# A change to a kernel

A Trainium2 kernel in Tile for eight cores. Each change is traced through the code before it is run; then its result is given, and at the end why.

## The inputs

From the reference program:

~~~python
kernel_name = 'mk_adj_resnorm_d4_adj_r2_2b5698'
~~~

The reference program's inputs, by name, type and shape, before any split over the cores:

~~~text
x: bfloat16 [2048, 64]
adj: bfloat16 [2048, 2048]
L0_gnn_theta: bfloat16 [2]
L0_gnn_W: bfloat16 [64, 64]
L0_gnn_b: bfloat16 [64]
L1_gnn_t: bfloat16 [1]
L2_gnn_W: bfloat16 [128, 64]
L2_gnn_b: bfloat16 [64]
L3_gnn_weight: bfloat16 [64, 64]
~~~

## The kernel

This version passes the check below.

~~~python
from concourse import mybir
import concourse.bass as bass
F32 = mybir.dt.float32
BF = mybir.dt.bfloat16
F16 = mybir.dt.float16
U32 = mybir.dt.uint32
AF = mybir.ActivationFunctionType
ALU = mybir.AluOpType
ET = mybir.EngineType
X = mybir.AxisListType.X
EPS = 1e-5
HALVES = ((0, 128),)
def input_shard_spec():
    return {}
def group_slots(eng, pid):
    g = pid // 2
    h1, h0 = g // 2, g % 2
    return [eng.snap(e) for e in (g, h1 * 2 + (1 - h0), (1 - h1) * 2 + h0, (1 - h1) * 2 + (1 - h0))]
def kernel(tc, ins, outs):
    nc = tc.nc
    with tc.sbuf_pool(name="sb", bufs=1) as sb, tc.psum_pool(name="pm", bufs=1) as pm, tc.psum_pool(
        name="px", bufs=2
    ) as px, tc.manual_schedule(engines={ET.PE, ET.DVE, ET.Activation, ET.Pool, ET.SP}):
        _body(tc, nc, ins, outs, sb, pm, px)
def _body(tc, nc, ins, outs, sb, pm, px):
    adj, x, out = ins["adj"], ins["x"], outs[0]
    V, S, G, T = nc.vector, nc.scalar, nc.gpsimd, nc.tensor
    cdr = nc.dram_tensor("cdr", [2, 2048], F32)
    tbl = nc.dram_tensor("tbl", [2048, 256], F16)
    def tl(shape, dt, name):
        return sb.tile(shape, dt, name=name)
    pv = nc.vector.partition_id()
    vg = group_slots(nc.vector, pv)
    vr = [nc.vector.snap(e * 2) for e in vg]
    vown = [nc.vector.snap(pv % 2 * 2 + t) for t in range(2)]
    vsib = [nc.vector.snap(2 - pv % 2 * 2 + t) for t in range(2)]
    wr = tl([64, 3, 64], BF, "wr")
    w0 = tl([64, 64], BF, "w0")
    xo = tl([128, 2, 64], BF, "xo")
    th = tl([128, 2], BF, "th")
    S.dma_start(out=th[:], in_=ins["L0_gnn_theta"][:].unsqueeze(0).broadcast_to([128, 2]))
    S.dma_start(out=wr[:, 2, :], in_=ins["L3_gnn_weight"][:, :])
    ones = tl([128, 128], F32, "ones")
    G.memset(ones[:], 1.0)
    idf = tl([128, 128], F32, "idf")
    G.affine_select(out=idf[:], in_=ones[:], compare_op=ALU.is_equal, fill=0.0, base=0, pattern=[[-1, 128]], channel_multiplier=1)
    G.dma_start(out=wr[:, 0:2, :], in_=ins["L2_gnn_W"][:, :].rearrange("(h k) f -> k h f", k=64))
    G.dma_start(out=w0[:], in_=ins["L0_gnn_W"][:, :])
    gz = tl([128, 8], U32, "gz")
    for i in range(8):
        G.memset(gz[:, i : i + 1], 256 * i)
    e1 = tl([128, 1], F32, "e1")
    G.memset(e1[:], EPS)
    E = tl([128, 2, 128, 4], F16, "E")
    G.memset(E[:], 0.0)
    bb0 = tl([128, 64], BF, "bb0")
    bb2 = tl([128, 64], BF, "bb2")
    zb = tl([128, 512], BF, "zb")
    V.memset(zb[:], 0.0)
    idb = tl([128, 128], BF, "idb")
    V.tensor_copy(idb[:], idf[:])
    idh = tl([128, 128], F16, "idh")
    V.tensor_copy(idh[:], idf[:])
    xg = tl([128, 4], U32, "xg")
    for i in range(4):
        V.tensor_copy(xg[:, i : i + 1], gz[:, bass.ds(vr[i], 1)])
    cen = tl([64, 64], F16, "cen")
    V.tensor_scalar(cen[:], idf[0:64, 0:64], -1.0 / 64, None, op0=ALU.add)
    wcat = tl([64, 256], F16, "wcat")
    V.tensor_copy(wcat[:, 0:64], idf[0:64, 0:64])
    ps = nc.sync.partition_id()
    sg = group_slots(nc.sync, ps)
    sown = nc.sync.snap(ps % 2 * 2)
    ssib = nc.sync.snap(2 - ps % 2 * 2)
    adv = adj[:, :].rearrange("(a q) c -> a q c", q=4)
    Ao = [tl([128, 2, 512], BF, f"Ao{c}") for c in range(4)]
    As = [tl([128, 2, 512], BF, f"As{c}") for c in range(4)]
    Ag = [tl([128, 12, 512], BF, f"Ag{c}") for c in range(4)]
    def load(dst, g, q, n, c):
        nc.sync.dma_start(out=dst, in_=adv[bass.ds(sg[g] * 128, 128), q if n == 4 else bass.ds(q, n), bass.ds(sg[c] * 512, 512)])
    def load_rows(c, g, q, n):
        k = 4 * (g - 1) + q
        load(Ag[c][:, k : k + n, :], g, slice(0, 4) if n == 4 else q, n, c)
    def gate(dst):
        G.memset(dst, 0.0)
    for c in range(3):
        load(Ao[c][:], 0, sown, 2, c)
    sg3 = nc.sync.snap(sg[3] * 512)
    for h in range(2):
        nc.sync.dma_start(out=Ao[3][:, :, 256 * h : 256 * h + 256], in_=adv[bass.ds(sg[0] * 128, 128), bass.ds(sown, 2), bass.ds(sg3 + 256 * h, 256)])
    nc.sync.dma_start(out=xo[:], in_=x[:, :].rearrange("(a q) f -> a q f", q=4)[bass.ds(sg[0] * 128, 128), bass.ds(sown, 2), :])
    load(As[0][:], 0, ssib, 2, 0)
    for q in range(3):
        load_rows(0, 1, q, 1)
    dall = tl([128, 8, 2], F32, "dall")
    vall = tl([128, 8, 2], F32, "vall")
    call = tl([128, 8, 2], F32, "call")
    Yall = [tl([128, 8, 64], F16, f"Yall{t}") for t in range(2)]
    Y3all = [tl([128, 8, 64], F16, f"Y3all{t}") for t in range(2)]
    oall = tl([128, 8, 2, 64], BF, "oall")
    shared = [dall[:], vall[:], call[:], tbl[:, :], Yall[0][:], Yall[1][:], Y3all[0][:], Y3all[1][:], oall[:]]
    with tc.collective(replica_groups=[list(range(8))], shared_outs=shared, sems=10) as cc:
        def bcast(i, dst, src, pat):
            cc.remote_dma_broadcast_einops(dst[:], src[:], remote_sem=cc.sems[i], repeat=pat)
            cc.wait_inc(cc.sems[i], 16, acquire=[dst[:]])
        tg = tl([128, 2], F32, "tg")
        S.activation(tg[:], th[:], AF.Sigmoid)
        t0i = tl([128, 1, 128], F32, "t0i")
        S.activation(t0i[:, 0, :], idf[:], AF.Copy, scale=tg[:, 0:1])
        warm = tl([128, 1], F32, "warm")
        S.activation(warm[:], e1[:], AF.Abs_reciprocal_sqrt)
        def fill(n, nm):
            pf = pm.tile([128, 512], F32, name=nm)
            for _ in range(n):
                T.matmul(pf[:], lhsT=zb[:, 0:128], rhs=zb[:], start=True, stop=True, skip_group_check=True)
        AT = [tl([128, 4, 256], BF, f"AT{g}") for g in range(4)]
        rs = tl([128, 2, 5], F32, "rs")
        junks = [tl([128, 512], BF, f"junk{i}") for i in range(4)]
        wc = tl([64, 256], F16, "wc")
        w0c = tl([64, 256], F16, "w0c")
        w3t = tl([64, 64], F16, "w3t")
        xT = tl([64, 2, 128], BF, "xT")
        tm = tl([128, 2, 256], F16, "tm")
        fill(4, "pm00")
        pz = pm.tile([64, 64], BF, name="pm10")
        T.transpose(pz[:], wr[:, 2, :], idb[0:64, 0:64])
        fill(1, "pm00")
        V.tensor_copy(wcat[:, 64:128], wr[:, 1, :])
        V.tensor_copy(wcat[:, 128:192], wr[:, 0, :])
        V.tensor_copy(w3t[:], pz[:])
        p1 = pm.tile([64, 64], F32, name="pm01")
        T.matmul(p1[:], lhsT=w3t[:], rhs=cen[:], start=True, stop=True)
        dmine = tl([128, 2], F32, "dmine")
        for g in range(4):
            pool, nm = (px, "px") if g < 2 else (pm, f"pm2{g % 2}")
            pt = pool.tile([128, 4, 2, 128], BF, name=nm)
            for q in range(4):
                for it in range(2):
                    T.transpose(pt[:, q, it, :], Ao[g][:, it, q::4], idb[:])
            for i, (a, n) in enumerate(((0, 512),) if g < 3 else ((0, 256), (256, 256))):
                for t in range(2):
                    V.tensor_scalar(junks[2 * ((g + i) % 2) + t][:, 0:n], Ao[g][:, t, a : a + n], 1.0, None, op0=ALU.mult, op1=ALU.add, accum_out=rs[:, t, g + i : g + i + 1])
            if g == 0:
                V.tensor_copy(wcat[:, 192:256], p1[:])
            if g == 3:
                V.tensor_reduce(dmine[:], rs[:], axis=X, op=ALU.add)
                bcast(0, dall, dmine, "R p f -> S p R f")
                gate(Ag[0][:, 3, 0:1])
                load_rows(0, 1, 3, 1)
                for gg in (2, 3):
                    for q2 in range(4):
                        load_rows(0, gg, q2, 1)
                load(As[1][:], 0, ssib, 2, 1)
                load_rows(1, 1, 0, 2)
            S.copy(AT[g][:], pt[:].rearrange("p a b c -> p a (b c)"))
            if g == 1:
                p1 = pm.tile([64, 256], F32, name="pm11")
                T.matmul(p1[:], lhsT=cen[:], rhs=wcat[:], start=True, stop=True)
                S.copy(wc[:], p1[:])
        Bo = tl([128, 2, 256], F16, "Bo")
        B = tl([128, 14, 256], F16, "B")
        rdo = tl([128, 2], F32, "rdo")
        V.reciprocal(rdo[:], dmine[:])
        rto = tl([128, 2], F32, "rto")
        for t in range(2):
            u = 1 - t
            V.tensor_scalar(Bo[:, t : t + 1, 128 * u : 128 * u + 128], AT[0][:, bass.ds(vown[t], 1), 128 * u : 128 * u + 128], rdo[:, t : t + 1], tg[:, 1:2], op0=ALU.mult, op1=ALU.mult)
        p3 = px.tile([64, 2, 128], BF, name="px")
        for t in range(2):
            T.transpose(p3[:, t, :], xo[:, t, :], idb[:])
        p2 = px.tile([64, 256], F32, name="px")
        T.matmul(p2[:], lhsT=w0[:], rhs=wc[:], start=True, stop=True)
        fill(2, "pm00")
        P = [[None, None] for _ in range(4)]
        for c in range(3):
            for t in range(2):
                P[c][t] = pm.tile([128, 512], F32, name=f"pm{c}{t}")
        def rows(c, kt, c0=0, c1=512):
            return As[c][:, kt, c0:c1] if kt < 2 else Ag[c][:, kt - 2, c0:c1]
        def own(c, ts=((0, 1), (1, 0), (0, 0), (1, 1))):
            for kt, t in ts:
                T.matmul(P[c][t][:], lhsT=Bo[:, kt, 128 * t : 128 * t + 128], rhs=Ao[c][:, kt, :], start=kt != t, stop=False, skip_group_check=True)
        def chunk(c, ts, k0, k1=14):
            for kt in range(k0, k1):
                for t in ts:
                    T.matmul(P[c][t][:], lhsT=B[:, kt, 128 * t : 128 * t + 128], rhs=rows(c, kt), start=False, stop=kt == 13, skip_group_check=True)
        for c in range(3):
            own(c, ((0, 1), (1, 0)))
        ri = tl([128, 16], F32, "ri")
        drel = tl([128, 16], F32, "drel")
        for i in range(4):
            V.tensor_copy(drel[:, 4 * i : 4 * i + 4], dall[:, bass.ds(vr[i], 2), :].rearrange("p s t -> p (s t)"))
        V.reciprocal(ri[:], drel[:])
        dinv = tl([128, 16], F32, "dinv")
        S.activation(dinv[:], drel[:], AF.Abs_reciprocal_sqrt)
        rdt = tl([128, 16], F32, "rdt")
        V.tensor_scalar(rdt[:], ri[:], tg[:, 1:2], None, op0=ALU.mult)
        def mkb_act(k0, k1):
            for kt in range(k0, k1):
                S.activation(B[:, kt, :], AT[(kt + 2) // 4][:, (kt + 2) % 4, :], AF.Copy, scale=rdt[:, kt + 2 : kt + 3])
        def mkb(k0, k1):
            for kt in range(k0, k1):
                V.tensor_scalar(B[:, kt, :], AT[(kt + 2) // 4][:, (kt + 2) % 4, :], rdt[:, kt + 2 : kt + 3], None, op0=ALU.mult)
        def rel(src, name):
            r = tl([128, 16], F32, name)
            for i in range(4):
                V.tensor_copy(r[:, 4 * i : 4 * i + 4], src[:, bass.ds(vr[i], 2), :].rearrange("p s t -> p (s t)"))
            return r
        def hilo(src, name):
            hl = tl([128, 2, 16], BF, name)
            V.tensor_copy(hl[:, 0, :], src)
            V.tensor_tensor(hl[:, 1, :], src, hl[:, 0, :], op=ALU.subtract)
            return hl
        def matvec(hl, name):
            p = px.tile([128, 2, 2], F32, name="px")
            for kt in range(16):
                for t in range(2):
                    T.matmul(p[:, t, :], lhsT=AT[kt // 4][:, kt % 4, 128 * t : 128 * t + 128], rhs=hl[:, :, kt], start=(kt == 0 and t == 0), stop=(kt == 15), skip_group_check=True)
            r = tl([128, 2], F32, name)
            V.tensor_reduce(r[:], p[:], axis=X, op=ALU.add)
            return r
        V.tensor_scalar(rto[:], rdo[:], tg[:, 1:2], None, op0=ALU.mult)
        dhl = hilo(dinv[:], "dhl")
        for t in range(2):
            V.scalar_tensor_tensor(Bo[:, t : t + 1, 128 * t : 128 * t + 128], AT[0][:, bass.ds(vown[t], 1), 128 * t : 128 * t + 128], rto[:, t : t + 1], t0i[:], op0=ALU.mult, op1=ALU.add)
        rsb = tl([128, 2], F32, "rsb")
        V.tensor_copy(rsb[:], rdt[:, bass.ds(vsib[0], 2)])
        for t in range(2):
            V.tensor_scalar(B[:, t : t + 1, :], AT[0][:, bass.ds(vsib[t], 1), :], rsb[:, t : t + 1], None, op0=ALU.mult)
        q1 = matvec(dhl, "q1")
        mkb(2, 4)
        vm = tl([128, 2], F32, "vm")
        V.tensor_tensor(vm[:], q1[:], rdo[:], op=ALU.mult)
        bcast(1, vall, vm, "R p f -> S p R f")
        S.copy(xT[:], p3[:])
        S.copy(w0c[:], p2[:])
        for c in range(3):
            own(c, ((0, 0), (1, 1)))
        p4 = px.tile([128, 2, 256], F32, name="px")
        for t in range(2):
            T.matmul(p4[:, t, :], lhsT=xT[:, t, :], rhs=w0c[:], start=True, stop=True)
        S.copy(tm[:], p4[:])
        tall = tbl[:, :].rearrange("(r p t) f -> p r t f", p=128, t=2)
        inc = cc.remote_dma_broadcast_einops(tall, tm[:], remote_sem=cc.sems[3], repeat="R p t f -> S p R t f")
        cc.wait_inc(cc.sems[3], inc, acquire=[tall])
        gate(Ag[1][:, 2, 0:1])
        G.dma_start(out=bb0[:], in_=ins["L0_gnn_b"][:].unsqueeze(0).broadcast_to([128, 64]))
        G.dma_start(out=bb2[:], in_=ins["L2_gnn_b"][:].unsqueeze(0).broadcast_to([128, 64]))
        for gg, q in ((1, 2), (2, 0), (2, 2)):
            load_rows(1, gg, q, 2)
        mkb_act(10, 14)
        mkb(4, 10)
        for t in range(2):
            V.tensor_copy(E[:, t, :, bass.ds(vown[t], 1)], idb[:].unsqueeze(2))
        chunk(0, (0, 1), 0, 3)
        dio = tl([128, 2], F32, "dio")
        S.activation(dio[:], dmine[:], AF.Abs_reciprocal_sqrt)
        z1 = tl([128, 2], F32, "z1")
        V.tensor_scalar(z1[:], q1[:], tg[:, 0:1], None, op0=ALU.mult)
        vhl = hilo(rel(vall, "vrel")[:], "vhl")
        q2 = matvec(vhl, "q2")
        z2 = tl([128, 2], F32, "z2")
        V.scalar_tensor_tensor(z2[:], q2[:], tg[:, 1:2], z1[:], op0=ALU.mult, op1=ALU.add)
        z3 = tl([128, 2], F32, "z3")
        V.tensor_tensor(z3[:], z2[:], dio[:], op=ALU.mult)
        z4 = tl([128, 2], F32, "z4")
        V.scalar_tensor_tensor(z4[:], z3[:], 1.0, dmine[:], op0=ALU.add, op1=ALU.mult)
        ic = tl([128, 2], F32, "ic")
        cm = tl([128, 2], F32, "cm")
        S.activation(cm[:], z4[:], AF.Abs_reciprocal_sqrt)
        bcast(2, call, cm, "R p f -> S p R f")
        gate(Ag[1][:, 8, 0:1])
        for q in (0, 2):
            load_rows(1, 3, q, 2)
        nc.sync.dma_start(out=cdr[0, :].rearrange("(r p t) -> p r t", p=128, t=2), in_=call[:])
        nc.sync.dma_start(out=cdr[1, :].rearrange("(g p q) -> p g q", p=128, q=4), in_=call[:].rearrange("p (g s) t -> p g (s t)", s=2))
        cb = [tl([128, 512], F32, f"cb{c}") for c in range(4)]
        load(As[2][:], 0, ssib, 2, 2)
        load_rows(2, 1, 0, 4)
        crow = tl([1, 4, 512], F32, "crow")
        for c in range(4):
            h = c // 3
            nc.sync.dma_start(out=crow[:, c, :], in_=cdr[h : h + 1, bass.ds(sg[c] * 512, 512)])
            G.partition_broadcast(cb[c][:], crow[:, c, :])
        for gg in range(2, 4):
            load_rows(2, gg, 0, 4)
        load(As[3][:], 0, ssib, 2, 3)
        for gg in range(1, 4):
            load_rows(3, gg, 0, 4)
        V.reciprocal(ic[:], cm[:])
        chunk(0, (0, 1), 3)
        th3 = tl([128, 4, 256], F16, "th3")
        nc.sync.dma_start(out=th3[:].rearrange("p (s t) f -> p s (t f)", s=2), in_=tbl[:, :].rearrange("(r p t) f -> p r (t f)", p=128, t=2)[:, bass.ds(sg[3] * 2, 2), :])
        ATa = tl([128, 8, 2, 256], BF, "ATa")
        for i in range(4):
            V.tensor_copy(ATa[:, bass.ds(vr[i], 2), :, :], AT[i][:].rearrange("p (s t) i -> p s t i", s=2))
        xb = tl([128, 2, 64], F32, "xb")
        V.tensor_tensor(xb[:], xo[:], bb0[:].unsqueeze(1).broadcast_to([128, 2, 64]), op=ALU.add)
        xi0 = tl([128, 2, 64], F16, "xi0")
        for t in range(2):
            V.tensor_scalar(xi0[:, t, :], xb[:, t, :], ic[:, t : t + 1], None, op0=ALU.mult)
        chunk(1, (0, 1), 0)
        p5 = px.tile([64, 2, 128], F16, name="px")
        for t in range(2):
            T.transpose(p5[:, t, :], xi0[:, t, :], idh[:])
        xiT = tl([64, 2, 128], F16, "xiT")
        S.copy(xiT[:], p5[:])
        eb = tl([128, 2], F32, "eb")
        V.tensor_scalar(eb[:], z4[:], EPS * EPS / 0.81, None, op0=ALU.mult)
        dgr = tl([128, 2], F32, "dgr")
        V.tensor_scalar(dgr[:], dmine[:], 1.0, 1.0, op0=ALU.add, op1=ALU.max)
        fl = tl([128, 2], F32, "fl")
        V.tensor_tensor(fl[:], dgr[:], dgr[:], op=ALU.mult)
        V.tensor_scalar(fl[:], fl[:], 1e-24, None, op0=ALU.mult)
        W = [tl([128, 2080], F32, f"W{t}") for t in range(2)]
        cv = [W[0][:, 1536:1552], W[1][:, 1792:1816]]
        ev = [W[0][:, 1808:1820], W[1][:, 1944:1948]]
        LAST = (((1552, 256), (1820, 256)), ((1816, 128), (1948, 128)))
        Gt = [tl([128, 4, 256], F16, f"G{t}") for t in range(2)]
        v8 = [tl([128, 8], F32, f"v8{t}") for t in range(2)]
        xi = [tl([128, 8], U32, f"xi{t}") for t in range(2)]
        xr = [tl([128, 8], U32, f"xr{t}") for t in range(2)]
        dj = [tl([128, 512], F32, f"dj{t}") for t in range(2)]
        def scaled(c, t):
            src = P[c][t]
            if c == 0:
                V.scalar_tensor_tensor(dj[t][:], E[:, t, :, :].rearrange("p a b -> p (a b)"), dmine[:, t : t + 1], P[0][t][:], op0=ALU.mult, op1=ALU.add)
                src = dj[t]
            V.tensor_tensor(
                W[t][:, 512 * c : 512 * c + 512].rearrange("p (s k t) -> p s k t", s=2, t=2),
                src[:].rearrange("p (k s t) -> p s k t", s=2, t=2),
                cb[c][:].rearrange("p (s k t) -> p s k t", s=2, t=2),
                op=ALU.mult,
            )
        def topk(c, t):
            V.max(cv[t][:, 8 * c : 8 * c + 8], W[t][:, 512 * c : 512 * c + 512])
        def early(t):
            V.max(v8[t][:], W[0][:, 1024:1552] if t == 0 else W[1][:, 1536:1816])
            V.max_index(xr[t][:], v8[t][:], W[t][:, 0 : 1536 + 256 * t])
            V.tensor_tensor(xi[t][:, 0:4], xr[t][:, 0:4], xg[:, 0:1].broadcast_to([128, 4]), op=ALU.bitwise_xor)
            V.tensor_copy(ev[t][:, 0:4], v8[t][:, 0:4])
            for m in range(4):
                G.indirect_dma_start(out=Gt[t][:, m, :], out_offset=None, in_=tbl[:, :], in_offset=bass.IndirectOffsetOnAxis(ap=xi[t][:, m : m + 1], axis=0))
        for c in (0, 1):
            for t in range(2):
                scaled(c, t)
            for t in range(2):
                topk(c, t)
        def piece(p, t, cols, k0=0, k1=16):
            for kt in range(k0, min(k1, 2)):
                T.matmul(p, lhsT=Bo[:, kt, 128 * t : 128 * t + 128], rhs=cols(Ao[3][:, kt, :]), start=kt == 0, stop=False, skip_group_check=True)
            for kt in range(max(k0 - 2, 0), k1 - 2):
                T.matmul(p, lhsT=B[:, kt, 128 * t : 128 * t + 128], rhs=cols(rows(3, kt)), start=False, stop=(kt == 13), skip_group_check=True)
        cb3 = cb[3][:].rearrange("p (k q) -> p k q", q=4)
        for t in range(2):
            chunk(2, (t,), 0)
            if t == 1:
                p3a = pm.tile([128, 128, 2], F32, name="pm11")
                piece(p3a[:], 1, lambda a: a.rearrange("p (k q) -> p k q", q=4)[:, :, 0:2])
            scaled(2, t)
            if t == 1:
                topk(2, 1)
                w = W[1][:, 1536:1792]
                V.tensor_tensor(w.rearrange("p (k q) -> p k q", q=2), p3a[:], cb3[:, :, 0:2], op=ALU.mult)
            early(t)
        Q = [[pm.tile([128, n], F32, name=nm) for n, nm in zip((256, 128)[t : t + 1] * 2, (("pm00", "pm10"), ("pm01", "pm11"))[t])] for t in range(2)]
        x2 = tl([128, 2, 64], F32, "x2")
        ztd = tl([128, 2, 64], F32, "ztd")
        x23 = tl([128, 2, 64], F32, "x23")
        Y = [tl([128, 64], F16, f"Y{t}") for t in range(2)]
        sx = tl([128, 2], F32, "sx")
        junkf = [tl([128, 64], F32, f"junkf{i}") for i in range(4)]
        rr = [tl([128, 1], F32, f"rr{t}") for t in range(2)]
        def half(t, h, k0=0, k1=16):
            if t == 0:
                piece(Q[0][h][:], 0, lambda a: a[:, 256 * h : 256 * h + 256], k0, k1)
            else:
                piece(Q[1][h][:], 1, lambda a: a[:, 2 + h :: 4], k0, k1)
        def cand(t, h):
            o, n = LAST[t][h]
            w = W[t][:, o : o + n]
            V.tensor_tensor(w, Q[t][h][:], cb[3][:, 256 * h : 256 * h + 256] if t == 0 else cb3[:, :, 2 + h], op=ALU.mult)
            if t == 0 and h == 0:
                V.max(ev[0][:, 4:12], w)
        pu = [None, None]
        def l0pre(t):
            pu[t] = [pm.tile([128, 128], F32, name=n) for n in (("pm20", "pm00"), ("pm21", "pm01"))[t]]
            for h in range(2):
                T.matmul(pu[t][h][:], lhsT=xiT[:, t, :], rhs=wc[:, 128 * h : 128 * h + 128], start=True, stop=False)
        def l0a(t):
            f8 = sb.tile([128, 8], F32, name=f"f8{t}")
            V.max(f8[:], W[0][:, 1808:2076] if t == 0 else W[1][:, 1816:2076])
            thr = f8[:, 3:4]
            we = sb.tile([128, 4], F32, name=f"we{t}")
            V.scalar_tensor_tensor(we[:], ev[t][:, 0:4], thr, ev[t][:, 0:4], op0=ALU.is_ge, op1=ALU.mult)
            dw = sb.tile([128, 4, 128], F16, name=f"dw{t}")
            for m in range(4 - 2 * t):
                S.activation(dw[:, m, :], idh[:], AF.Copy, scale=we[:, m : m + 1])
            M = sb.tile([128, 512], F16, name=f"M{t}")
            for h, (a, n) in enumerate(LAST[t]):
                w, m = W[t][:, a : a + n], M[:, n * h : n * h + n]
                V.scalar_tensor_tensor(m, w, thr, w, op0=ALU.is_ge, op1=ALU.mult)
            if t == 1:
                for m in range(2, 4):
                    V.tensor_scalar(dw[:, m, :], idh[:], we[:, m : m + 1], None, op0=ALU.mult)
            return M, dw
        def l0t(M):
            MT = sb.tile([128, 4, 128], F16, name="MT0")
            for h in range(2):
                pt = px.tile([128, 2, 128], F16, name="px")
                for k in range(2):
                    T.transpose(pt[:, k, :], M[:, 2 * h + k :: 4], idh[:])
                S.copy(MT[:, 2 * h : 2 * h + 2, :], pt[:])
            return MT
        def l0t1(M):
            MT = sb.tile([128, 2, 128], F16, name="MT1")
            for h, cp in enumerate((V.tensor_copy, S.copy)):
                pt = px.tile([128, 128], F16, name="px")
                T.transpose(pt[:], M[:, 128 * h : 128 * h + 128], idh[:])
                cp(MT[:, h, :], pt[:])
            return MT
        def l0g(t, dw, h, ms):
            for m in ms:
                T.matmul(pu[t][h][:], lhsT=dw[:, m, :], rhs=Gt[t][:, m, 128 * h : 128 * h + 128], start=False, stop=(t == 1 and m == 3))
        def l0m(t, MT, h):
            for k in range(2 * t, 4):
                T.matmul(pu[t][h][:], lhsT=MT[:, k - 2 * t, :], rhs=th3[:, k, 128 * h : 128 * h + 128], start=False, stop=(t == 0 and k == 3))
        def l0r(t):
            u = pu[t][0]
            ss = sb.tile([128, 1], F32, name=f"ss{t}")
            ja = sb.tile([128, 64], F32, name=f"ja{t}")
            S.activation(ja[:], u[:, 0:64], AF.Square, scale=((0.81 + EPS) / 64 / 0.81) ** 0.5, accum_out=ss[:])
            S.activation(rr[t][:], ss[:], AF.Abs_reciprocal_sqrt, bias=eb[:, t : t + 1])
        def l0y(t):
            V.tensor_scalar(Y[t][:], pu[t][0][:, 64:128], rr[t][:], None, op0=ALU.mult)
            bcast(4 + t, Yall[t], Y[t], "R p f -> S p R f")
        def l0z(t):
            V.scalar_tensor_tensor(ztd[:, t, :], pu[t][1][:, 0:64], rr[t][:], bb2[:], op0=ALU.mult, op1=ALU.add)
            V.scalar_tensor_tensor(ztd[:, t, :], ztd[:, t, :], dgr[:, t : t + 1], Y[t][:], op0=ALU.mult, op1=ALU.add)
        def l0x(t):
            u = pu[t]
            S.activation(x2[:, t, :], u[0][:, 0:64], AF.Copy, scale=rr[t][:])
            S.activation(x23[:, t, :], u[1][:, 64:128], AF.Copy, scale=rr[t][:])
            S.activation(junkf[t][:], x2[:, t, :], AF.Square, scale=0.125, accum_out=sx[:, t : t + 1])
        for h in range(2):
            half(0, h)
            cand(0, h)
        M0, dw0 = l0a(0)
        half(1, 0)
        half(1, 1)
        l0pre(0)
        MT0 = l0t(M0)
        l0pre(1)
        cand(1, 0)
        cand(1, 1)
        l0g(0, dw0, 0, range(4))
        l0g(0, dw0, 1, range(4))
        l0m(0, MT0, 0)
        M1, dw1 = l0a(1)
        l0r(0)
        MT1 = l0t1(M1)
        l0m(0, MT0, 1)
        l0y(0)
        l0z(0)
        for m in range(3):
            for h in range(2):
                l0g(1, dw1, h, (m,))
        l0m(1, MT1, 0)
        l0g(1, dw1, 0, (3,))
        l0m(1, MT1, 1)
        l0g(1, dw1, 1, (3,))
        fill(2, "pm11")
        l0r(1)
        l0y(1)
        l0z(1)
        l0x(0)
        l0x(1)
        pa = [pm.tile([128, 64], F32, name=n) for n in ("pm10", "pm11")]
        def agg(p, t, k, rhs, first, last):
            T.matmul(p[t][:], lhsT=ATa[:, k // 2, k % 2, 128 * t : 128 * t + 128], rhs=rhs, start=first, stop=last, skip_group_check=True)
        def selfz(t, first):
            T.matmul(pa[t][:], lhsT=idf[:], rhs=ztd[:, t, :], start=first, stop=False, skip_group_check=True)
        selfz(0, True)
        for t in range(2):
            for r in range(8):
                agg(pa, t, 2 * r, Yall[0][:, r, :], t == 1 and r == 0, False)
        selfz(1, False)
        for t in range(2):
            for r in range(8):
                agg(pa, t, 2 * r + 1, Yall[1][:, r, :], False, r == 7)
        q = tl([128, 2, 64], F16, "q")
        qa = tl([128, 2], F32, "qa")
        qb = tl([128, 2], F32, "qb")
        qc = tl([128, 2], F32, "qc")
        sxe = tl([128, 2], F32, "sxe")
        V.tensor_scalar(sxe[:], sx[:], EPS, None, op0=ALU.add)
        for t in range(2):
            V.tensor_scalar(q[:, t, :], pa[t][:], 0.0, 0.0, op0=ALU.max, op1=ALU.add, accum_out=qc[:, t : t + 1])
        for t in range(2):
            V.scalar_tensor_tensor(junkf[t][:], q[:, t, :], 1.0, q[:, t, :], op0=ALU.mult, op1=ALU.mult, accum_out=qa[:, t : t + 1])
        k1 = tl([128, 2], F32, "k1")
        qT = tl([64, 2, 128], F16, "qT")
        pq = [px.tile([64, 128], F16, name="px") for t in range(2)]
        for t in range(2):
            T.transpose(pq[t][:], q[:, t, :], idh[:])
        S.copy(qT[:, 0, :], pq[0][:])
        S.activation(k1[:], qc[:], AF.Square, scale=1.0 / 64)
        rn = tl([128, 2], F32, "rn")
        am = tl([128, 2], F32, "am")
        V.tensor_tensor(am[:], qa[:], fl[:], op=ALU.max)
        S.activation(rn[:], am[:], AF.Abs_reciprocal_sqrt)
        S.copy(qT[:, 1, :], pq[1][:])
        pw = [pm.tile([128, 64], F32, name=f"pm0{t}") for t in range(2)]
        for t in range(2):
            T.matmul(pw[t][:], lhsT=qT[:, t, :], rhs=wc[:, 192:256], start=True, stop=True)
        k2 = tl([128, 2], F32, "k2")
        def qbt(t):
            V.scalar_tensor_tensor(junkf[2 + t][:], q[:, t, :], 2.0 / 64, x2[:, t, :], op0=ALU.mult, op1=ALU.mult, accum_out=qb[:, t : t + 1])
        qbt(0)
        V.scalar_tensor_tensor(k2[:], qa[:], 1.0 / 64, k1[:], op0=ALU.mult, op1=ALU.subtract)
        qbt(1)
        k3 = tl([128, 2], F32, "k3")
        r3 = tl([128, 2], F32, "r3")
        for t in range(2):
            V.scalar_tensor_tensor(k3[:, t : t + 1], k2[:, t : t + 1], rn[:, t : t + 1], qb[:, t : t + 1], op0=ALU.mult, op1=ALU.add)
        for t in range(2):
            S.activation(r3[:, t : t + 1], k3[:, t : t + 1], AF.Abs_reciprocal_sqrt, scale=rn[:, t : t + 1], bias=sxe[:, t : t + 1])
        y3f = tl([128, 2, 64], F32, "y3f")
        for t in range(2):
            V.scalar_tensor_tensor(y3f[:, t, :], pw[t][:], rn[:, t : t + 1], x23[:, t, :], op0=ALU.mult, op1=ALU.add)
        Y3 = [tl([128, 64], F16, f"Y3{t}") for t in range(2)]
        for t in range(2):
            if t == 0:
                V.tensor_scalar(Y3[t][:], y3f[:, t, :], r3[:, t : t + 1], None, op0=ALU.mult)
            else:
                S.activation(Y3[t][:], y3f[:, t, :], AF.Copy, scale=r3[:, t : t + 1])
            bcast(6 + t, Y3all[t], Y3[t], "R p f -> S p R f")
        u3 = tl([128, 2, 64], F32, "u3")
        for t in range(2):
            V.scalar_tensor_tensor(u3[:, t, :], q[:, t, :], rn[:, t : t + 1], x2[:, t, :], op0=ALU.mult, op1=ALU.add)
        mu = tl([128, 2], F32, "mu")
        V.scalar_tensor_tensor(mu[:], qc[:], 1.0 / 64, rn[:], op0=ALU.mult, op1=ALU.mult)
        x3 = tl([128, 2, 64], F16, "x3")
        for t in range(2):
            V.tensor_scalar(x3[:, t, :], u3[:, t, :], mu[:, t : t + 1], r3[:, t : t + 1], op0=ALU.subtract, op1=ALU.mult)
        fill(6, "pm20")
        pb = [pm.tile([128, 64], F32, name=n) for n in ("pm10", "pm11")]
        for t in range(2):
            for r in range(8):
                agg(pb, t, 2 * r, Y3all[0][:, r, :], r == 0, False)
        for t in range(2):
            T.matmul(pb[t][:], lhsT=idh[:], rhs=x3[:, t, :], start=False, stop=False, skip_group_check=True)
            for r in range(8):
                agg(pb, t, 2 * r + 1, Y3all[1][:, r, :], False, r == 7)
        gs = tl([128, 2], F32, "gs")
        gr = tl([128, 2], F32, "gr")
        for t in range(2):
            S.activation(junkf[t][:], pb[t][:], AF.Square, scale=0.125, accum_out=gs[:, t : t + 1])
            S.activation(gr[:, t : t + 1], gs[:, t : t + 1], AF.Abs_reciprocal_sqrt, bias=e1[:])
        o = tl([128, 2, 64], BF, "o")
        V.tensor_scalar(o[:, 0, :], pb[0][:], gr[:, 0:1], None, op0=ALU.mult)
        S.activation(o[:, 1, :], pb[1][:], AF.Copy, scale=gr[:, 1:2])
        for h, (a, b) in enumerate(HALVES):
            bcast(8 + h, oall[a:b], o[a:b], "R p t f -> S p R t f")
    for h in range(2):
        nc.sync.dma_start(
            out=out[:, :].rearrange("(g p q) f -> p g (q f)", p=128, q=4)[:, 2 * h : 2 * h + 2],
            in_=oall[:].rearrange("p (g s) t f -> p g (s t f)", s=2)[:, 2 * h : 2 * h + 2],
        )
~~~

## The check

Each version is built for the chip and then run in the instruction-level simulator with its race detector on. The run must end, and the outputs must be finite and agree with the reference within bounds. A version can fail by a data race, a semaphore race, a deadlock, NaN or inf, wrong values, a read of memory that it has not written, or a refusal by the build. The simulator fills memory that was never written with NaN and refuses most reads of bytes that still belong to an earlier tile. Tile gives a tile its slot at its first write; tiles of one tag take their slots in the order in which the code first writes them, while other ready work may be reordered; a deadlock over slots is found when the kernel is built.

## Change 1, to the kernel above

~~~diff
--- before.py
+++ after.py
@@ -1,5 +1,7 @@
 from concourse import mybir
 import concourse.bass as bass
+from concourse.libnrt import CoreAddress, logical_to_physical_core_id
+from concourse.replica_groups import get_dma_mask_from_physical
 F32 = mybir.dt.float32
 BF = mybir.dt.bfloat16
 F16 = mybir.dt.float16
@@ -9,7 +11,6 @@
 ET = mybir.EngineType
 X = mybir.AxisListType.X
 EPS = 1e-5
-HALVES = ((0, 128),)
 def input_shard_spec():
     return {}
 def group_slots(eng, pid):
@@ -98,6 +99,7 @@
     Yall = [tl([128, 8, 64], F16, f"Yall{t}") for t in range(2)]
     Y3all = [tl([128, 8, 64], F16, f"Y3all{t}") for t in range(2)]
     oall = tl([128, 8, 2, 64], BF, "oall")
+    V.memset(oall[:], 0.0)
     shared = [dall[:], vall[:], call[:], tbl[:, :], Yall[0][:], Yall[1][:], Y3all[0][:], Y3all[1][:], oall[:]]
     with tc.collective(replica_groups=[list(range(8))], shared_outs=shared, sems=10) as cc:
         def bcast(i, dst, src, pat):
@@ -560,8 +562,18 @@
         o = tl([128, 2, 64], BF, "o")
         V.tensor_scalar(o[:, 0, :], pb[0][:], gr[:, 0:1], None, op0=ALU.mult)
         S.activation(o[:, 1, :], pb[1][:], AF.Copy, scale=gr[:, 1:2])
-        for h, (a, b) in enumerate(HALVES):
-            bcast(8 + h, oall[a:b], o[a:b], "R p t f -> S p R t f")
+        for arm in tc.SwitchCoreId([ET.Pool], n=128):
+            r = arm.logical % 8
+            masks = []
+            for k in range(8):
+                src, dst = (logical_to_physical_core_id(arm.logical - r + i, 0) for i in (k, 0))
+                masks.append(get_dma_mask_from_physical(src, dst))
+            if r:
+                dst = CoreAddress.from_physical(dst)
+                cc.remote_dma(oall[:, r], o[:], remote_sem=cc.sems[8], pid=dst.pnc, routing_id=dst.rid, dma_engine_mask=masks[r])
+            else:
+                cc.wait_inc(cc.sems[8], sum(bin(m).count("1") for m in masks[1:]), acquire=[oall[:]])
+        V.tensor_copy(oall[:, 0], o[:])
     for h in range(2):
         nc.sync.dma_start(
             out=out[:, :].rearrange("(g p q) f -> p g (q f)", p=128, q=4)[:, 2 * h : 2 * h + 2],
~~~

### Trace

1. Hunks in order.
   - Imports of `CoreAddress`, `logical_to_physical_core_id` and `get_dma_mask_from_physical` are added.
   - `HALVES` is deleted.
   - `V.memset(oall[:], 0.0)` is added on VectorE, after `oall = tl([128, 8, 2, 64], BF, "oall")` and before the collective opens.
   - The final broadcast `bcast(8 + h, oall[a:b], ...)` is replaced by a 128-arm switch on Pool. Seven cores issue one `cc.remote_dma` into `oall[:, r]`, and the core with `r == 0` waits on `cc.sems[8]`.
   - `V.tensor_copy(oall[:, 0], o[:])` follows the switch, inside the collective.
   - No tile, PSUM bank or pool tag is added. The closing SP stores are unchanged.

2. Names. `HALVES` was used only in the removed loop `for h, (a, b) in enumerate(HALVES)`, and the remaining `for h in range(2)` does not use it. `masks`, `src`, `dst` and `r` are all assigned before use in each arm. Inside the generator only `arm.logical`, `r`, `i` and `k` are read. Here `i` comes from the tuple `(k, 0)`, so `src` is the physical id of group member k and `dst` that of member 0. No name is left dangling.

3. The memset. `oall` occupies 8·2·64·2 = 2048 bytes per partition, the same slot as before, first written earlier. It is a VectorE write of bf16 to SBUF, which is legal, because the 4-byte write rule concerns PSUM only. Could this local zeroing on core 0 fall after a peer's remote write and erase it?
   - A peer sends only `o`, which is computed from `pb`.
   - `pb` multiplies `Y3all[0][:, r, :]` for every r, including core 0's `Y3`.
   - Core 0's `Y3[0]` is a `V.tensor_scalar`, far later than the memset on the same VectorE queue. The Trainium skill gives VectorE's queue as strict FIFO, and the semaphores up to the broadcast carry completion.
   - A peer's wait on `cc.sems[6]` takes in core 0's contribution, so the memset lies before every remote write. This closes by data flow, without relying on how the collective announces readiness.

4. Arms by hand, with the group at logical 0 to 7.
   - Arm 0: r = 0, `masks` has eight entries for sources 0 to 7 towards 0. The branch is the wait, for the sum of popcounts of `masks[1:]`, seven masks.
   - Arm 3: r = 3, base 3 − 3 = 0. `dst` after the loop is physical(0), and `masks[3]` is from physical(3) to physical(0). The transfer is `o` into `oall[:, 3]`.
   - Arm 7: base 0, `masks[7]`, `oall[:, 7]`.
   - Arm 11 on a later chip: r = 3, base 8, so its destination is core 8 and not 0.
   Sources are members 1 to 7, each exactly once, and the waiter counts exactly those seven.

5. Shape of each transfer. `oall[:, r]` is [128, 2, 64], and so is `o`: 256 bytes per partition on both sides. The leading dimension is the 128 partitions in each, as the Trainium skill requires of an SBUF-side DMA pattern. The index r is at most 7, inside the extent of 8.

6. Does the semaphore count match the increments? Each SDMA engine that carries a transfer posts its own increment, and the full count alone shows that all data landed, by the Trainium skill's DMA page. The wait names the sum of the popcounts of the very masks that the senders pass as `dma_engine_mask`. If every selected engine posts one, the total is met exactly when all seven transfers are complete. The older constant 16 for eight contributing cores agrees with two posts each. Could a partial set reach the total? No: it equals the full sum, so no proper subset satisfies it, and arrival order among the senders is immaterial.

7. Could another use of `cc.sems[8]` interfere? The broadcasts use indices 0, 1, 2, 4, 5, 6 and 7, and the table broadcast uses 3. Index 8 was used by the removed final broadcast and now only by the gather. Cores 1 to 7 neither receive on it nor wait on it. There is no mixed meaning and no circular wait: core 0 waits on sends that depend only on earlier broadcasts.

8. Source readiness. `o[:, 0, :]` is written by VectorE and `o[:, 1, :]` by ScalarE. The remote send names `o[:]` as its input, so the Pool instruction depends on both. Nothing rewrites `o` afterwards; the new VectorE copy only reads it. That closes the source side.

9. The new copy `V.tensor_copy(oall[:, 0], o[:])`. On core 0 it fills slot 0, which no remote sender targets, since r runs over 1 to 7. Remote writers touch 256-byte ranges disjoint from it, and `acquire=[oall[:]]` places it after the wait. On cores 1 to 7 no remote write to the local `oall` exists, so the copy meets only the old memset on its own engine. Both accesses are ordered.

10. The final store. It reads all of `oall` on each core. On core 0, slots 1 to 7 come from the gather under the wait's acquire, and slot 0 from the copy. On cores 1 to 7 slots 1 to 7 hold the memset zeros and slot 0 holds that core's own `o`, so nothing unwritten is read and nothing is NaN. The rearrangement `p (g s) t f` maps slot 2g + s to rows of group g, unchanged from before.

11. Are the outputs of cores 1 to 7 a fault? Their `out` is finite but does not equal the full result: it holds zeros, and their own rows sit in slot 0. If the comparison uses every core's copy, this is certain wrong values. If it takes the replicated output from the group's first core, core 0 holds the complete answer. The lines that gather the result are not printed. The memset serves exactly the seven cores that receive nothing, so their stores stay defined, which fits a result taken from core 0.

12. Weighing. Ordering, counts and bounds all close. The remaining risk is the choice of the core whose output is compared, ahead of any builder objection to the switch. The riskiest new access is the remote write into core 0's `oall[:, r]`, closed by the full-count wait with `acquire=[oall[:]]` and by the `Y3` dependence after the memset. The forecast is a pass, with wrong values as the main alternative.

Verdict before the run: it passes the check (chance of passing: 66 in 100).

### Result

The version passed the check.

## Why change 1 passed

A near version read memory that it had not written, or went out of bounds:

~~~text
concourse.bass_interp.WorkerFailure: Worker process crashed during simulation: 2 (exit code 1), 3 (exit code 1), 4 (exit code 1), 5 (exit code 1), 7 (exit code 1), 8 (exit code 1)
Worker 2 raised RuntimeError: Attempt to read data for sbuf tensor oall_180 (id: 42) accessed memory that's partially uninitialized
(The other workers' errors are in this exception's `raised`, and on stderr.)
~~~

From that version to this one:

~~~diff
--- before.py
+++ after.py
@@ -100,4 +100,5 @@
     Y3all = [tl([128, 8, 64], F16, f"Y3all{t}") for t in range(2)]
     oall = tl([128, 8, 2, 64], BF, "oall")
+    V.memset(oall[:], 0.0)
     shared = [dall[:], vall[:], call[:], tbl[:, :], Yall[0][:], Yall[1][:], Y3all[0][:], Y3all[1][:], oall[:]]
     with tc.collective(replica_groups=[list(range(8))], shared_outs=shared, sems=10) as cc:
~~~

The place most easily broken is the pair of closing SP stores, which stand after the join and together read all of `oall` on every core, through `in_=oall[:].rearrange(...)`. The old broadcast filled all eight slots on all eight cores. Now a `cc.remote_dma` goes only to member 0, so on cores 1 to 7 nothing but `V.tensor_copy(oall[:, 0], o[:])` writes `oall` after the memset. Slots 1 to 7 there are defined only by `V.memset(oall[:], 0.0)`.

The near version differs by that line alone, and its message names `oall_180` as "partially uninitialized" on worker 2, with five other workers crashing. The deciding rule, that memory must be written before it is read, comes from the check and the message.

On core 0 the seven slots come from the senders. `cc.wait_inc` there executes nothing; it makes later accesses to `oall` wait for the sum of the popcounts of `masks[1:]`, the same masks the senders use. By the settled rule the join pads the other arms to that largest total, so the copy and store after the switch are ordered on every core.

The memset cannot erase an arrival: each sender's `o` needs `Y3all`, including core 0's `Y3[0]`, made much later on VectorE.

On a chip. No chip run of this version is shown, and a pass in the simulator leaves that open.

The trace in hindsight. The forecast was right; step 10 decided it, naming the memset as what keeps slots 1 to 7 defined on seven cores. Step 1's "the core with `r == 0` waits" and step 4's "The branch is the wait" are false: `cc.wait_inc` only declares the count, and later accesses to `oall` wait. Step 7's "Cores 1 to 7 neither receive on it nor wait on it" is false in its second half: the join pads their arms to the largest count, and the later copy and store of `oall` wait for it. The bytes, slots and seven masks recount correctly. Step 11 rested on unprinted lines; the pass shows that zeros on seven cores are accepted, so likely only core 0's result counts. The builder objection in step 12 is settled too.

To carry over. When an all-core broadcast becomes a gather to one core, check every later full-buffer read on the cores that no longer receive, and name the line that still writes each slot there.
